# A change to a kernel

A Trainium2 kernel in raw Bass. Each change is traced through the code before it is run; then its result is given, and at the end why.

## The inputs

From the reference program:

~~~python
kernel_name = 'mk_decoder_postln_d2_seqx_r8_21abf2'
~~~

The reference program's inputs, by name, type and shape:

~~~text
x: float32 [2, 512, 128]
ctx_768: float32 [2, 77, 96]
mask_1x1xSxS2_bk0: bool [1, 1, 512, 77]
L0_attn_ln_g: float32 [128]
L0_attn_ln_b: float32 [128]
L0_attn_Wq: float32 [128, 128]
L0_attn_bq: float32 [128]
L0_attn_Wk: float32 [128, 128]
L0_attn_bk: float32 [128]
L0_attn_Wv: float32 [128, 128]
L0_attn_bv: float32 [128]
L0_attn_Wo: float32 [128, 128]
L0_attn_bo: float32 [128]
L0_xattn_ln_gamma: float32 [128]
L0_xattn_ln_beta: float32 [128]
L0_xattn_Wq: float32 [128, 1024]
L0_xattn_Wkv: float32 [96, 2048]
L0_xattn_Wo: float32 [1024, 128]
L0_xattn_bo: float32 [128]
L0_ffn_shared_w1: float32 [512, 128]
L0_ffn_shared_b1: float32 [512]
L0_ffn_shared_w2: float32 [128, 512]
L0_ffn_shared_b2: float32 [128]
L0_ffn_router_w: float32 [8, 128]
L0_ffn_router_b: float32 [8]
L0_ffn_spec_w1: float32 [8, 512, 128]
L0_ffn_spec_b1: float32 [8, 512]
L0_ffn_spec_w2: float32 [8, 128, 512]
L0_ffn_spec_b2: float32 [8, 128]
L1_attn_ln_w: float32 [128]
L1_attn_ln_b: float32 [128]
L1_attn_Wq: float32 [128, 128]
L1_attn_Wk: float32 [128, 128]
L1_attn_Wv: float32 [128, 256]
L1_attn_Wb: float32 [128, 4]
L1_attn_o_norm_w: float32 [64]
L1_attn_Wo: float32 [256, 128]
L1_xattn_Wq: float32 [128, 128]
L1_xattn_bq: float32 [128]
L1_xattn_Wk: float32 [96, 128]
L1_xattn_bk: float32 [128]
L1_xattn_Wv: float32 [96, 128]
L1_xattn_bv: float32 [128]
L1_xattn_Wo: float32 [128, 128]
L1_xattn_bo: float32 [128]
L1_xattn_ln_gamma: float32 [128]
L1_xattn_ln_beta: float32 [128]
L1_ffn_gate_w: float32 [8, 128]
L1_ffn_expert_gate: float32 [8, 352, 128]
L1_ffn_expert_up: float32 [8, 352, 128]
L1_ffn_expert_down: float32 [8, 128, 352]
L1_ffn_shared_gate: float32 [352, 128]
L1_ffn_shared_up: float32 [352, 128]
L1_ffn_shared_down: float32 [128, 352]
~~~

## The kernel

This version passes the check below. Parts that the changes do not touch are left out, as marked.

~~~python
import numpy as np
import concourse.bass as bass
from concourse import mybir
from contextlib import ExitStack
FP = mybir.dt.float32
U32 = mybir.dt.uint32
I32 = mybir.dt.int32
U8 = mybir.dt.uint8
F16 = mybir.dt.float16
ALU = mybir.AluOpType
ACT = mybir.ActivationFunctionType
AX = mybir.AxisListType
P = 128
B, S, D = 2, 512, 128
HT = S // P
NT = B * HT
CTX, CD = 77, 96
XH, XD = 16, 64
XI = XH * XD
E = 8
NE = E + 1
F0 = 512
# ... lines 23 to 25 left out
GH, GK, GV = 4, 32, 64
CH = 32
NC = S // CH
NM = HT * GH
EH = 16
EP = EH * CTX
EK = (EP + P - 1) // P
ARENA = 17600
XS, WS, HS = 2.0 ** 10, 2.0 ** 6, 2.0 ** 4
PASSES = ((0, 0), (0, 1), (1, 0))
WG = 3
MAGIC = float(0x5F3759DF)
COLS = ["a_g", "a_b", "a_bq", "a_bk", "a_bv", "x_g", "x_b", "d_g", "d_b", "e_bq", "d_on"]
ROWS = [("a_bo", 128), ("x_bo", 128), ("f_b2", 128), ("e_bq", 128), ("e_bk", 128), ("e_bv", 128),
        ("e_bo", 128), ("e_g", 128), ("e_b", 128), ("f_rb", 8)]
ROFF = {}
# ... lines 42 to 45 left out
RTOT = _o
TABS = [("ident", 128), ("head8", 128), ("low_incl", 32),
        ("blk_neg", 128), ("head4", GH), ("ehead", EH), ("iota", 8), ("vmask", EK * 144)]
TOFF = {}
# ... lines 50 to 53 left out
TTOT = _o
def program(nc, a):
    ctx = ExitStack()
    with ctx:
        def sb(name, shape, dt=FP):
            return ctx.enter_context(nc.sbuf_tensor(name, shape, dt))
        def sem(name):
            return ctx.enter_context(nc.semaphore(name))
        ps = ctx.enter_context(nc.psum_tensor("ps", [P, 8, 512], FP))
# ... lines 63 to 79 left out
        router = sb("router", [P, 2, E])
        wd = sb("wd", [P, 516])
        wdo = sb("wdo", [P, 2, 128])
        we = sb("we", [P, 2, 128])
        wekv = sb("wekv", [CD, 256])
        def tab(n):
            return tabs[:, TOFF[n][0]:TOFF[n][0] + TOFF[n][1]]
        def row(n):
            return rows[:, ROFF[n][0]:ROFF[n][0] + ROFF[n][1]]
        def col(n):
            return cols[:, COLS.index(n):COLS.index(n) + 1]
        ident = tab("ident")
        z = sb("z", [P, NT, D])
        xT = sb("xT", [P, B * S])
        res = sb("res", [P, NT, D])
        pre = sb("pre", [P, NT, D])
# ... lines 96 to 98 left out
        arena = sb("arena", [P, ARENA])
        hid = sb("hid", [P, 2, 4, 512])
        sm = sb("sm", [P, 512])
        idx = sb("idx", [P, HT, 8], U32)
# ... lines 103 to 105 left out
        class Carve:
            def __init__(self, room, size):
                self.at, self.room, self.size = 0, room, size
            def __call__(self, *dims):
                n = int(np.prod(dims))
                v = self.room[:, self.at:self.at + n]
                self.at += n
                assert self.at <= self.size, self.at
                names = " ".join(f"d{i}" for i in range(len(dims)))
                if len(dims) > 1:
                    v = v.rearrange(f"p ({names}) -> p {names}", **{f"d{i}": d for i, d in enumerate(dims) if i})
                return v
        cut = Carve(arena, ARENA)
        a_qkv = cut(3, B * S)
        a_kd, a_vd, a_vs = cut(S), cut(S), cut(S)
        a_prod, a_th, a_o = cut(B * S), cut(B * S), cut(B * S)
        cut = Carve(arena, ARENA)
        b_q = cut(8, 512)
        b_s = cut(3, XH * CTX)
        assert cut.at >= 3 * B * S + 3 * S + 3 * B * S
        b_kT = cut(8, B, 2, CTX)
        b_v = cut(B, XI)
        b_pT = cut(16, 128)
        b_oT = cut(2, XI).bitcast(F16).rearrange("p a (s c n) -> p a s c n", s=2, c=8)
        b_wo = cut(XI).bitcast(F16).rearrange("p (s c d) -> p s c d", s=2, c=8)
        cut = Carve(arena, ARENA)
        d_qk = cut(2, HT, 8, GK)
        d_r = cut(2, HT, GH, GV + GK)
        d_u = cut(2, HT, GH, GV)
        d_w = cut(2, HT, GH * GK)
        d_S = cut(NC, 2, GV)
        d_P = cut(2 * NM, CH)
        pbd = cut(2 * NM, 128)
        sbd = cut(2, 2, GH * GV)
        d_o = d_r.rearrange("p b t h w -> p (b t h w)")[:, 0:2 * HT * GH * GV].rearrange(
            "p (b t h w) -> p b t h w", b=2, t=HT, h=GH)
        d_sq = d_u
        inv_a = sb("inv_a", [P, CH * CH])
        inv_x = sb("inv_x", [P, CH * CH])
        inv_t = sb("inv_t", [P, 256])
        mbd = w1f[:, 0:2 * NM * 128].rearrange("p (m j) -> p m j", j=128)
        ybd = w2f[:, 0:2 * NM * 128].rearrange("p (m j) -> p m j", j=128)
        d_T = wx[:, 0:3072].rearrange("p (b w n) -> p b w n", b=2, w=3)
        d_wT = wx[:, 3072:4096].rearrange("p (b n) -> p b n", b=2)
        e_kv = sb("e_kv", [CTX, B, 272])
        e_k1 = xT[:, 0:B * CTX].rearrange("p (b k) -> p b k", b=B)
        flat = hid[:, :, :, :].rearrange("p a c n -> p (a c n)")
        e_sq = flat[0:CTX, 0:B * 128].rearrange("p (b n) -> p b n", b=B)
        e_kT = flat[:, 0:B * EK * P].rearrange("p (b n) -> p b n", b=B)
        cut = Carve(w1f, NE * F0)
        e_qs = cut(NT, D)
        e_q = cut(B, S)
        e_o = cut(2, D)
        e_oT = cut(2, D)
        e_pT = [cut(EK, P), w2f[:, B * EK * 144:B * EK * 144 + EK * P].rearrange("p (k n) -> p k n", k=EK)]
        e_vb = w2f[:, 0:B * EK * 144].rearrange("p (b k n) -> p b k n", b=B, k=EK)
        VB = -(-EK // 3)
        VG = [(b, k, min(k + 3, EK)) for b in range(B) for k in range(0, EK, 3)]
        FD = NE * 2 * F1
        FW = FD + NE * 3 * D
        f_gu = arena[:, 0:FD].bitcast(F16).rearrange("p (s e f) -> p s e f", s=2, e=NE)
        f_dn = arena[:, FD:FW].bitcast(F16).rearrange("p (s e f) -> p s e f", s=2, e=NE)
        assert FW + 3 * WG * 2 * F1 + B * S <= ARENA
        xs, hp = [], []
        for at_x, at_h, c in ((0, B * S, C0), (FW + 3 * WG * 2 * F1, FW, 3)):
            xs.append(arena[:, at_x:at_x + B * S].bitcast(F16).rearrange("p (b s n) -> p b s n", b=B, s=2))
            hp.append(arena[:, at_h:at_h + 1024 * c].bitcast(F16).rearrange(
                "p (a s c n) -> p a s c n", a=2, s=2, n=512))
        SPLITS = []
        for name, dst, w in (("w1", w1, F0), ("w2", w2, F0), ("f_gu", f_gu, 2 * F1), ("f_dn", f_dn, 3 * D)):
            for k in range(0, NE, WG):
                n = len(SPLITS)
                if n < 4:
                    stage = hid[:, n % 2, :, :].rearrange("p c n -> p (c n)")[:, 0:WG * w]
                elif n < 6:
                    o = FW + (n - 4) * WG * F0
                    stage = arena[:, o:o + WG * w]
                else:
# ... lines 184 to 188 left out
        def s(name):
            if name not in sems:
                sems[name] = sem(name)
            return sems[name]
        LOADS = [("x", res[:, :, :], a["x"].rearrange("(t p) d -> p t d", p=P)),
# ... lines 194 to 204 left out
                 ("fb1", fb1[:, :, :], a["fb1"]),
                 ("wd", wd[:, :], a["wd"]),
                 ("wdo", wdo[:, :, :], a["wdo"]),
                 ("we", we[:, :, :], a["we"]),
                 ("wekv", wekv[:, :], a["wekv"]),
                 ("spread", spread[:, :], a["spread"])]
        def need(eng, *names):
            for n in names:
                eng.wait_ge(s("in_" + n), 16)
        A, X, F, G, EX, H = range(6)
        def turn_bank(use, half):
            return {(EX, 0): 3, (EX, 1): 5, (H, 0): 5, (F, 0): 0}.get((use, half), 6 + half)
        def logit_bank(which, half):
            return (2, 4)[which] if half == 0 else 7
        FB = (0, 2, 6)
        EQ = (0, 6)
        EQT = (1, 7)
        def nth(use, half):
            return 2 * use + half + 1
        def tok(half):
            return slice(half * S, half * S + S)
        def til(half):
            return slice(half * HT, half * HT + HT)
        NI = NT + 3
        RING = []
# ... lines 230 to 236 left out
        RAT = {e: n for n, e in enumerate(RING)}
        def ring(n):
            return 3 + n % 3
        def ringed(kind, i, r):
            return 1 + sum(e[0] != "y" for e in RING[:RAT[(kind, i, r)]])
        def ring_free(eng, n):
            if n >= 3:
                kind, i, r = RING[n - 3]
                if kind == "y":
                    eng.wait_ge(s("b_yadd"), i + 1)
                else:
                    eng.wait_ge(s("b_ringed"), ringed(kind, i, r))
        rs = [sm[:, 48:64], sm[:, 448:464], sm[:, 464:480]]
        def r_l(half):
            return sm[:, 64 + 32 * half:96 + 32 * half].rearrange("p (t e) -> p t e", e=E)
        def r_e(half):
            return sm[:, 160 + 32 * half:192 + 32 * half].rearrange("p (t e) -> p t e", e=E)
        block = ctx.enter_context(nc.Block())
        @block.sync
        def _(sp):
            for name, dst, src in LOADS:
                sp.dma_start(dst, src).then_inc(s("in_" + name), 16)
            for n, (src, stage, _) in enumerate(SPLITS):
                if n in (2, 3, 9, 10, 11):
                    sp.wait_ge(s("w_split"), n - 1 if n < 6 else n - 2)
                if n == 4:
                    sp.wait_ge(s("b_yadd"), NT)
                if n == 6:
                    sp.wait_ge(s("d_sq"), HT)
                sp.dma_start(stage, src).then_inc(s("in_split%d" % n), 16)
            for half in range(2):
# ... lines 268 to 272 left out
        def _(pool):
# ... lines 274 to 277 left out
            def split_up(stage, high, low, done, turned=0):
                scale = wscale[:, 0:1].unsqueeze(1).to_broadcast(list(stage.shape))
                nc.gpsimd.tensor_tensor(high, stage, scale, ALU.mult)
                highs[0] += 1
                nc.gpsimd.tensor_tensor(stage, stage, scale, ALU.mult).then_inc(s("w_high"), 1)
                pool.wait_ge(s("w_high"), highs[0])
                if turned:
                    pool.wait_ge(s("d_oT_ps"), turned)
                nc.gpsimd.tensor_tensor(low, stage, high, ALU.subtract).then_inc(s(done), 1)
            def split(n):
                _, stage, dst = SPLITS[n]
                pool.wait_ge(s("in_split%d" % n), 16)
                split_up(stage, dst[:, 0], dst[:, 1], "w_split", 4 if n == 6 else 0)
# ... lines 291 to 294 left out
            def weigh(t):
                pool.wait_ge(s("b_rs"), t + 1)
                sc = b_s[:, t % 3, :].rearrange("p (h k) -> p h k", k=CTX)
                nc.gpsimd.tensor_tensor(sc, sc, rs[t % 3].unsqueeze(2).to_broadcast([P, XH, CTX]),
                                        ALU.mult).then_inc(s("b_prob"), 1)
# ... lines 300 to 367 left out
            for n in range(6 * NE):
                g, c = divmod(n, 3)
                w = F1C[c][1]
                pool.wait_ge(s("f_high"), n + 1)
                nc.gpsimd.tensor_tensor(hp[1][0:w, g % 2, 1, c, :], hid[0:w, g % 2, c, :],
                                        hp[1][0:w, g % 2, 0, c, :], ALU.subtract).then_inc(s("f_low"), 1)
        @block.scalar
        def _(act):
            def turn(use, half, g=None, b=None):
                act.wait_ge(s("turned"), nth(use, half))
                kw = dict(scale=col(g), bias=col(b)) if g else {}
                nc.scalar.activation(xT[:, tok(half)], ps[:, turn_bank(use, half), :], ACT.Identity, **kw).then_inc(
                    s("xT_ready"), 1)
            need(act, "cols")
            for half in range(2):
                turn(A, half, "a_g", "a_b")
                for j, bias in enumerate(("a_bq", "a_bk", "a_bv")):
                    act.wait_ge(s("a_qkv_ps"), 3 * half + j + 1)
                    nc.scalar.activation(a_qkv[:, j, tok(half)], ps[:, 3 * half + j, :], ACT.Identity,
# ... lines 387 to 392 left out
            for g in range(7):
                act.wait_ge(s("b_kv_ps"), g + 1)
                if g < 3:
                    w = min(3, 8 - 3 * g)
                    for k in range(2):
                        q = slice(XD * k, XD * k + XD)
                        ins = nc.scalar.activation(
                            b_kT[q, 3 * g:3 * g + w, :, k, :],
# ... lines 401 to 407 left out
            def b_exp(t):
                act.wait_ge(s("b_sub"), t + 1)
                nc.scalar.activation(b_s[:, t % 3, :], b_s[:, t % 3, :], ACT.Exp).then_inc(s("b_exp"), 1)
            def split_x(which, half):
                use = (F, H)[which]
                if (use, half) != (H, 0):
                    turn(use, half)
                act.wait_ge(s("xT_ready"), nth(use, half))
                nc.scalar.activation(xs[which][:, half, 0, :], xT[:, tok(half)], ACT.Copy, scale=XS).then_inc(
                    s("x_high"), 1)
            def r_exp(which, half):
                act.wait_ge(s("r_shift"), 2 * which + half + 1)
                nc.scalar.activation(r_e(half), r_e(half), ACT.Exp).then_inc(s("r_exp"), 1)
            turn(X, 0, "x_g", "x_b")
            for i in range(NI):
# ... lines 423 to 439 left out
                if i == NT + 1:
                    split_x(0, 0)
                if i < NT and i != HT - 1:
                    b_exp(i)
                if 2 <= i < NT + 2:
# ... lines 445 to 451 left out
            for half in range(2):
                for e in range(NE):
                    g = NE * half + e
                    if g == 0:
                        need(act, "fb1")
                        act.wait_ge(s("w_split"), 4)
                    if g >= 2:
                        act.wait_ge(s("c_y"), g - 1)
                    for c in range(C0 + 1):
                        if c < C0:
                            if g >= 2:
                                act.wait_ge(s("c_low"), C0 * (g - 2) + c + 1)
                            act.wait_ge(s("c_h_ps"), C0 * g + c + 1)
                            nc.scalar.activation(hid[:, g % 2, c, :], ps[:, c, :], ACT.Gelu_apprx_tanh,
                                                 bias=fb1[:, e, c:c + 1], scale=1.0 / (XS * WS)).then_inc(
                                s("c_h"), 1)
                        if c >= 1:
                            act.wait_ge(s("c_h"), C0 * g + c)
                            nc.scalar.activation(hp[0][:, g % 2, 0, c - 1, :], hid[:, g % 2, c - 1, :], ACT.Copy,
                                                 scale=HS).then_inc(s("c_high"), 1)
                    if g == 3:
                        split_x(0, 1)
                        r_exp(0, 1)
                    if g == 2 * NE - 3:
                        turn(G, 0, "d_g", "d_b")
                    if e == 1:
                        act.wait_ge(s("c_combT_ps"), half + 1)
                        nc.scalar.activation(combT[:, half, :], ps[0:E, 6 + half, :], ACT.Copy,
                                             scale=WS * HS).then_inc(s("c_combT"), 1)
            for half in range(2):
                if half == 1:
                    turn(G, 1, "d_g", "d_b")
                act.wait_ge(s("c_low"), C0 * (2 * NE - 1 + half))
                for t in range(HT):
                    act.wait_ge(s("d_qkv"), HT * half + t + 1)
                    nc.scalar.activation(hid[:, half, t, :], ps[:, 4 * half + t, :], ACT.Silu).then_inc(
                        s("d_silu"), 1)
                act.wait_ge(s("d_silu"), HT * half + HT)
                nc.scalar.activation(d_sq[:, half, :, :, :].rearrange("p t h w -> p t (h w)"),
                                     hid[:, half, :, 0:256], ACT.Square).then_inc(s("d_qksq"), 1)
                act.wait_ge(s("d_beta_ps"), half + 1)
                nc.scalar.activation(sm[:, 128 + 16 * half:144 + 16 * half], ps[:, 4 * half, 0:16], ACT.Tanh,
                                     scale=0.5).then_inc(s("d_tanh"), 1)
            act.wait_ge(s("e_kv_ps"), 1)
            nc.scalar.activation(e_kv[:, :, 0:256], ps[0:CTX, 3, :].rearrange("p (b n) -> p b n", b=B),
                                 ACT.Copy).then_inc(s("e_kv"), 1)
            for half in range(2):
                for w in range(3):
                    act.wait_ge(s("d_turn_ps"), 3 * half + w + 1)
                    nc.scalar.activation(d_T[:, half, w, :], ps[:, 4 * half + w, :], ACT.Copy).then_inc(
                        s("d_turn"), 1)
            act.wait_ge(s("d_ab"), 1)
            nc.scalar.activation(d_P.rearrange("p (b t) i -> p b t i", b=8),
                                 ps[:, :, 0:256].rearrange("p b (t w i) -> p b t w i", t=HT, w=2)[:, :, :, 1, :],
                                 ACT.Copy).then_inc(s("d_pt"), 1)
            act.wait_ge(s("e_kT_ps"), 1)
            nc.scalar.activation(e_k1, ps[:, 0, 0:B * CTX].rearrange("p (b k) -> p b k", b=B),
                                 ACT.Copy).then_inc(s("e_k1"), 1)
            for half in range(2):
                act.wait_ge(s("d_uw_ps"), half + 1)
                uw = ps[:, 4 * half:4 * half + 4, 0:384].rearrange("p t (h w) -> p t h w", h=GH)
                for t in range(HT):
                    nc.scalar.activation(d_u[:, half, t, :, :], uw[:, t, :, 0:GV], ACT.Copy)
                    ins = nc.scalar.activation(d_w[:, half, t, :].rearrange("p (h k) -> p h k", h=GH),
                                               uw[:, t, :, GV:96], ACT.Copy)
                ins.then_inc(s("d_uw"), 1)
            for n, half in enumerate((1, 0)):
                act.wait_ge(s("d_wT_ps"), n + 1)
                nc.scalar.activation(d_wT[:, half, :], ps[:, 4 * half, :], ACT.Copy).then_inc(s("d_wT"), 1)
            for t in range(HT):
                act.wait_ge(s("d_o_ps"), t + 1)
                o = ps[:, 6 + t % 2, :].rearrange("p (b n) -> p b n", b=2)
                nc.scalar.activation(d_o[:, :, t, :, :].rearrange("p b h w -> p b (h w)"), o, ACT.Copy)
                nc.scalar.activation(d_sq[:, :, t, :, :].rearrange("p b h w -> p b (h w)"), o,
                                     ACT.Square).then_inc(s("d_sq"), 1)
            def e_spread(groups):
                for n in groups:
                    b, k0, k1 = VG[n]
                    act.wait_ge(s("e_vb_ps"), n + 1)
                    nc.scalar.activation(e_vb[:, b, k0:k1, :],
                                         ps[:, 4 + n % 2, 0:144 * (k1 - k0)].rearrange("p (k n) -> p k n", n=144),
                                         ACT.Copy).then_inc(s("e_spread"), 1)
# ... lines 534 to 540 left out
            def e_queries(half):
                act.wait_ge(s("e_q_ps"), half + 1)
                nc.scalar.activation(e_q[:, half, :], ps[:, EQ[half], :], ACT.Copy).then_inc(s("e_q"), 1)
# ... lines 544 to 568 left out
            def f_high(n):
                g, c = divmod(n, 3)
                w = F1C[c][1]
                if n == 0:
                    act.wait_ge(s("w_split"), 12)
                act.wait_ge(s("f_h"), n + 1)
                if g >= 2:
                    act.wait_ge(s("f_y"), g - 1)
                nc.scalar.activation(hp[1][0:w, g % 2, 0, c, :], hid[0:w, g % 2, c, :], ACT.Copy).then_inc(
                    s("f_high"), 1)
            for n in range(6 * NE):
# ... lines 580 to 583 left out
                act.wait_ge(s("f_gate_ps"), n + 1)
                nc.scalar.activation(hid[0:w, g % 2, c, :], ps[0:w, FB[c], :], ACT.Silu,
                                     scale=1.0 / (XS * WS)).then_inc(s("f_silu"), 1)
                if n >= 1:
# ... lines 588 to 593 left out
        def _(dve):
            done = [0]
            def link(ins):
                done[0] += 1
                ins.then_inc(s("dve_chain"), 1)
                dve.wait_ge(s("dve_chain"), done[0])
            def inv_sqrt(v, y, w, last=False):
                link(nc.vector.tensor_scalar(y.bitcast(I32), v.bitcast(I32), -0.5, MAGIC, ALU.mult, ALU.add))
                link(nc.vector.tensor_tensor(w, y, y, ALU.mult))
                link(nc.vector.scalar_tensor_tensor(w, w, 0.375 ** 0.5, v, ALU.mult, ALU.mult))
                link(nc.vector.scalar_tensor_tensor(w, w, -1.25 / 0.375 ** 0.5, w, ALU.add, ALU.mult))
                link(nc.vector.scalar_tensor_tensor(y, w, 1.875, y, ALU.add, ALU.mult))
                link(nc.vector.tensor_tensor(w, y, y, ALU.mult))
                link(nc.vector.scalar_tensor_tensor(w, w, -0.5, v, ALU.mult, ALU.mult))
                ins = nc.vector.scalar_tensor_tensor(y, w, 1.5, y, ALU.add, ALU.mult)
                return ins if last else link(ins)
            def norm(src, dst, half):
                link(norm_sums(src, half))
                return norm_apply(src, dst, half)
            def norm_sums(src, half):
                norm_stats(src, half)
                return norm_root(half)
            def norm_stats(src, half):
                for t in range(HT * half, HT * half + HT):
                    ins = nc.vector.bn_stats(bn6[:, t, :], src[:, t, :])
                link(ins)
                for t in range(HT * half, HT * half + HT):
                    ins = nc.vector.bn_aggr(bn2[:, t, :], bn6[:, t, :])
                link(ins)
            def norm_root(half):
                v, w, y = rt[:, 0, 0:HT], rt[:, 1, 0:HT], rt[:, 2, 0:HT]
                link(nc.vector.tensor_scalar(v, bn2[:, til(half), 1], 1e-5, None, ALU.add))
                return inv_sqrt(v, y, w, last=True)
            def norm_apply(src, dst, half):
                y = rt[:, 2, 0:HT]
                for t in range(HT):
                    ins = nc.vector.tensor_scalar(dst[:, HT * half + t, :], src[:, HT * half + t, :],
                                                  bn2[:, HT * half + t, 0:1], y[:, t:t + 1],
                                                  ALU.subtract, ALU.mult)
                return ins
            def rowb(n, k):
                return row(n).unsqueeze(1).to_broadcast([P, k, ROFF[n][1]])
            def shift(which, half, extra):
                L, Ex = r_l(half), r_e(half)
                dve.wait_ge(s("r_logit"), 2 * which + half + 1)
                lp = ps[:, logit_bank(which, half), 0:HT * E].rearrange("p (t e) -> p t e", e=E)
                if extra is None:
                    link(nc.vector.tensor_copy(L, lp))
                else:
                    link(nc.vector.tensor_tensor(L, lp, rowb(extra, HT), ALU.add))
                m = sm[:, 300:304]
                link(nc.vector.tensor_reduce(m, L, AX.X, ALU.max))
                nc.vector.tensor_tensor(Ex, L, m.unsqueeze(2).to_broadcast([P, HT, E]),
                                        ALU.subtract).then_inc(s("r_shift"), 1)
# ... lines 648 to 702 left out
            def join(half, bank, name, n):
                dve.wait_ge(s(name), n)
                link(nc.vector.tensor_tensor(pre[:, til(half), :],
                                             ps[:, bank, :].rearrange("p (t d) -> p t d", t=HT),
                                             pre[:, til(half), :], ALU.add))
# ... lines 708 to 714 left out
            def low_x(which, half):
                dve.wait_ge(s("x_high"), 2 * which + half + 1)
                nc.vector.scalar_tensor_tensor(xs[which][:, half, 1, :], xT[:, tok(half)], XS,
                                               xs[which][:, half, 0, :], ALU.mult, ALU.subtract).then_inc(
                    s("x_low"), 1)
            def to_experts(half):
                norm_apply(pre, res, half).then_inc(s("z_ready"), 1)
                dve.wait_ge(s("z_ready"), nth(F, half))
                link(nc.vector.tensor_tensor(pre[:, til(half), :], res[:, til(half), :],
                                             rowb("f_b2", HT), ALU.add))
# ... lines 725 to 768 left out
            def gather(which, half, e, bank):
                for t in range(HT * half, HT * half + HT):
                    y = ps[:, bank, 128 * (t % HT):128 * (t % HT) + 128]
                    if e == 0:
                        ins = nc.vector.scalar_tensor_tensor(pre[:, t, :], y, 1.0 / (WS * HS), pre[:, t, :],
                                                             ALU.mult, ALU.add)
                    else:
                        ins = nc.vector.scalar_tensor_tensor(pre[:, t, :], y, comb[:, t, e - 1:e],
                                                             pre[:, t, :], ALU.mult, ALU.add)
                return ins
            def c_low(g):
                for c in range(C0):
                    dve.wait_ge(s("c_high"), C0 * g + c + 1)
                    nc.vector.scalar_tensor_tensor(hp[0][:, g % 2, 1, c, :], hid[:, g % 2, c, :], HS,
                                                   hp[0][:, g % 2, 0, c, :], ALU.mult,
                                                   ALU.subtract).then_inc(s("c_low"), 1)
            route(0, 0, 0.0)
            def twice(half):
                nc.vector.tensor_tensor(pre[:, til(half), :], res[:, til(half), :], res[:, til(half), :],
                                        ALU.add)
# ... lines 789 to 821 left out
            for half in range(2):
                v = hid[:, half, :, :]
                qk = v[:, :, 0:256].rearrange("p t (h k) -> p t h k", k=GK)
                beta = sm[:, 128 + 16 * half:144 + 16 * half]
                dve.wait_ge(s("d_qksq"), half + 1)
                sq = d_sq[:, half, :, :, :].rearrange("p t h w -> p (t h w)").rearrange(
                    "p (t h k) -> p t h k", t=HT, h=8)
# ... lines 829 to 863 left out
            link(nc.vector.tensor_scalar(inv_x[:, CH:CH * CH:2 * CH + 2], inv_a[:, CH:CH * CH:2 * CH + 2], -1.0,
                                         None, ALU.mult))
            def at(buf, off, *dims):
                row_len = int(np.prod(buf.shape[1:]))
                return bass.AP(tensor=buf[:, :].tensor, offset=off,
                               ap=[[row_len, P]] + [list(d) for d in dims])
# ... lines 870 to 887 left out
                        def piece(v, n):
                            buf, o, si, sk, sj, sg = v
                            if g > ni:
                                return at(buf, o + si * n, (sg, g), (sk, nk), (sj, nj))
                            return at(buf, o + sg * n, (si, ni), (sk, nk), (sj, nj))
# ... lines 893 to 913 left out
            def d_square_sums(t):
                dve.wait_ge(s("d_sq"), t + 1)
                return nc.vector.tensor_reduce(vv.rearrange("p (b t h) -> p b t h", b=2, t=HT)[:, :, t, :],
                                               d_sq[:, :, t, :, :], AX.X, ALU.add)
            def d_less_ws(t):
                dve.wait_ge(s("d_ws"), t + 1)
                u = d_u[:, :, t, :, :].rearrange("p b h w -> p b (h w)")
                nc.vector.tensor_tensor(u, u, ps[:, 4 + t % 2, :].rearrange("p (b n) -> p b n", b=2),
                                        ALU.subtract).then_inc(s("d_u"), 1)
# ... lines 923 to 999 left out
            def f_acc(g):
                dve.wait_ge(s("f_y"), g + 1)
                gather(1, g // NE, g % NE, 4 + g % 2).then_inc(s("f_acc"), 1)
                dve.wait_ge(s("f_acc"), g + 1)
                if g == NE or g == 2 * NE - 1:
                    link(norm_sums(pre, g // (NE + 1)))
                if g == NE + 1 or g == 2 * NE - 1:
                    norm_apply(pre, res, g // (NE + 2)).then_inc(s("out_ready"), 1)
# ... lines 1008 to 1030 left out
        def _(pe):
            mm = nc.tensor.matmul
            def turn(use, half, src):
                pe.wait_ge(s("z_ready"), nth(use, half))
                for t in range(HT):
                    ins = nc.tensor.transpose(ps[:, turn_bank(use, half), 128 * t:128 * t + 128],
                                              src[:, HT * half + t, :], ident)
                ins.then_inc(s("turned"), 1)
            need(pe, "tabs")
            for half in range(2):
# ... lines 1041 to 1044 left out
                for j in range(3):
                    mm(ps[:, 3 * half + j, :], wa[:, j, :], xT[:, tok(half)], start=True, stop=True).then_inc(
                        s("a_qkv_ps"), 1)
            for half in range(2):
                pe.wait_ge(s("a_prod"), half + 1)
                mm(ps[:, 3 * half, :], tab("head8"), a_prod[:, tok(half)], start=True, stop=True).then_inc(
                    s("a_gap"), 1)
            need(pe, "ctxT", "wxkv")
            for g in range(7):
# ... lines 1054 to 1064 left out
                if g == 1:
                    for half in range(2):
                        pe.wait_ge(s("a_o"), half + 1)
                        for t in range(HT):
                            ins = mm(ps[:, 3 * half + 1, 128 * t:128 * t + 128],
                                     a_o[:, S * half + 128 * t:S * half + 128 * t + 128], wa[:, 3, :],
                                     start=True, stop=True)
                        ins.then_inc(s("a_y"), 1)
            need(pe, "wxq")
            pe.wait_ge(s("b_kv"), 7)
            turn(X, 0, z)
            def b_queries(half):
                if half == 0:
                    pe.wait_ge(s("xT_ready"), nth(X, 0))
                for r in range(8):
                    n = RAT[("q", half, r)]
                    ring_free(pe, n)
                    mm(ps[:, ring(n), :], wxq[:, 128 * r:128 * r + 128], xT[:, tok(half)],
                       start=True, stop=True).then_inc(s("b_ring"), 1)
            def b_scores(t):
                if t % HT == 0:
                    pe.wait_ge(s("b_ringed"), ringed("q", t // HT, 7))
                if t >= 1:
                    pe.wait_ge(s("b_max"), t)
                for r in range(8):
                    ins = mm(ps[:, r // 3, 2 * CTX * (r % 3):2 * CTX * (r % 3 + 1)],
                             b_q[:, r, 128 * (t % HT):128 * (t % HT) + 128],
                             b_kT[:, r, t // HT, :, :].rearrange("p a k -> p (a k)"), start=True, stop=True)
                ins.then_inc(s("b_sc"), 1)
            def b_turn_p(t):
                pe.wait_ge(s("b_prob"), t + 1)
                for r in range(4):
                    n = RAT[("pT", t, r)]
                    ring_free(pe, n)
                    for j in range(4):
                        h = 4 * r + j
                        ins = nc.tensor.transpose(ps[0:CTX, ring(n), 128 * j:128 * j + 128],
                                                  b_s[:, t % 3, CTX * h:CTX * h + CTX], ident)
                    ins.then_inc(s("b_ring"), 1)
            def b_values(t):
                pe.wait_ge(s("b_ringed"), ringed("pT", t, 3))
                if t >= 1:
                    pe.wait_ge(s("b_low"), t)
                else:
                    pe.wait_ge(s("xT_ready"), nth(X, 1))
                for h in range(XH):
                    q, k = XD * (h % 2), 128 * (h // 2 % 4)
                    ins = mm(ps[q:q + XD, 6 + h // 8, k:k + 128], b_v[0:CTX, t // HT, XD * h:XD * h + XD],
                             b_pT[0:CTX, h, :], start=True, stop=True, tile_position=(0, q))
                ins.then_inc(s("b_pv"), 1)
            def b_project(t):
                n = RAT[("y", t, 0)]
                if t == 0:
                    pe.wait_ge(s("b_wo"), 1)
                ring_free(pe, n)
                pe.wait_ge(s("b_low"), t + 1)
                for k in range(8):
                    for i, (p, q) in enumerate(PASSES):
                        ins = mm(ps[:, ring(n), 0:128], b_oT[:, t % 2, p, k, :], b_wo[:, q, k, :],
                                 start=(k == 0 and i == 0), stop=(k == 7 and i == 2))
                ins.then_inc(s("b_ring"), 1)
            for i in range(NI):
# ... lines 1127 to 1141 left out
            def logits(which, half):
                pe.wait_ge(s("xT_ready"), nth(H if which else F, half))
                for t in range(HT):
                    ins = mm(ps[:, logit_bank(which, half), E * t:E * t + E],
                             xT[:, S * half + 128 * t:S * half + 128 * t + 128], router[:, which, :],
                             start=True, stop=True)
                ins.then_inc(s("r_logit"), 1)
            need(pe, "router", "fb2")
            logits(0, 0)
            def c_hidden(g, chunks=range(C0)):
                half, e = divmod(g, NE)
                if e == 0:
                    pe.wait_ge(s("x_low"), half + 1)
                    pe.wait_ge(s("w_split"), 3)
                for c in chunks:
                    if g >= 1:
                        pe.wait_ge(s("c_h"), C0 * (g - 1) + c + 1)
                    if g == 0 and c == 2:
                        pe.wait_ge(s("r_shift"), 1)
                    if g == 0 and c == 3:
                        pe.wait_ge(s("b_yadd"), NT)
                    for i, (p, q) in enumerate(PASSES):
                        ins = mm(ps[:, c, :], w1[:, p, e, 128 * c:128 * c + 128], xs[0][:, half, q, :],
                                 start=(i == 0), stop=(i == 2))
                    ins.then_inc(s("c_h_ps"), 1)
            def c_out(g):
                half, e = divmod(g, NE)
                pe.wait_ge(s("c_low"), C0 * (g + 1))
                if g < NE and g % WG == 0:
                    pe.wait_ge(s("w_split"), 4 + g // WG)
                if g >= 2:
                    pe.wait_ge(s("c_acc"), g - 1)
                for t in range(HT):
                    for c in range(C0):
                        for i, (p, q) in enumerate(PASSES):
                            ins = mm(ps[:, 4 + g % 2, 128 * t:128 * t + 128],
                                     hp[0][:, g % 2, p, c, 128 * t:128 * t + 128],
                                     w2[:, q, e, D * c:D * c + D],
                                     start=(c == 0 and i == 0), stop=(c == C0 - 1 and i == 2))
                ins.then_inc(s("c_y"), 1)
            def d_project(half):
                pe.wait_ge(s("xT_ready"), nth(G, half))
                if half == 0:
                    need(pe, "wd")
                    pe.wait_ge(s("c_h"), C0 * 2 * NE)
                for t in range(HT):
                    mm(ps[:, 4 * half + t, :], xT[:, S * half + 128 * t:S * half + 128 * t + 128],
                       wd[:, 0:512], start=True, stop=True).then_inc(s("d_qkv"), 1)
            def d_betas(half):
                pe.wait_ge(s("d_silu"), HT * half + 1)
                for t in range(HT):
                    ins = mm(ps[:, 4 * half, 4 * t:4 * t + 4],
                             xT[:, S * half + 128 * t:S * half + 128 * t + 128], wd[:, 512:516],
                             start=True, stop=True)
                ins.then_inc(s("d_beta_ps"), 1)
            c_hidden(0, (0, 1))
            b_project(NT - 1)
            for g in range(2 * NE + 1):
                if g < 2 * NE:
                    c_hidden(g, range(C0) if g else (2, 3))
                if g == 2 * NE:
                    d_project(0)
                if g >= 1:
                    c_out(g - 1)
                if g == 3:
                    turn(F, 1, res)
                    logits(0, 1)
                if g == 2 * NE - 4:
                    turn(G, 0, z)
                if g % NE == 1:
                    half = g // NE
                    if half < 2:
                        pe.wait_ge(s("r_comb"), half + 1)
                        for t in range(HT):
                            ins = nc.tensor.transpose(ps[0:E, 6 + half, 128 * t:128 * t + 128],
                                                      comb[:, HT * half + t, :], ident)
                        ins.then_inc(s("c_combT_ps"), 1)
                        pe.wait_ge(s("c_combT"), half + 1)
                        for t in range(HT):
                            ins = mm(ps[:, 6 + half, 128 * t:128 * t + 128],
                                     combT[:, half, 128 * t:128 * t + 128], fb2[:, :], start=True, stop=True)
                        ins.then_inc(s("c_b2"), 1)
            need(pe, "wdo")
            d_betas(0)
            turn(G, 1, z)
            d_project(1)
            d_betas(1)
            need(pe, "wekv", "spread")
            for b in range(B):
                ins = mm(ps[0:CTX, 3, 256 * b:256 * b + 256], ctxT[:, CTX * b:CTX * b + CTX], wekv[:, :],
                         start=True, stop=True)
            ins.then_inc(s("e_kv_ps"), 1)
            def d_turns(half):
                pe.wait_ge(s("d_norm"), half + 1)
                for w in range(3):
                    for t in range(HT):
                        src = (d_qk[:, half, t, 4:8, :], d_P[:, NM * half + GH * t:NM * half + GH * t + GH, :], d_qk[:, half, t, 0:4, :])[w]
                        ins = nc.tensor.transpose(ps[:, 4 * half + w, 128 * t:128 * t + 128], src, ident)
                    ins.then_inc(s("d_turn_ps"), 1)
            for half in range(2):
                d_turns(half)
                pe.wait_ge(s("d_turn"), 3 * half + 3)
                if half == 0:
                    pe.wait_ge(s("e_kv"), 1)
                for h in range(GH):
                    q = slice(GK * h, GK * h + GK)
                    for t in range(HT):
                        for c in range(4):
                            n = 128 * t + CH * c
                            ins = mm(ps[CH * c:CH * c + CH, 4 * half + h, 64 * t:64 * t + 64],
                                     d_T[q, half, 0, n:n + CH], d_T[q, half, 1:3, n:n + CH],
                                     start=True, stop=True, tile_position=(GK * h, CH * c))
                ins.then_inc(s("d_gram"), 1)
            pe.wait_ge(s("d_r"), 2)
            pe.wait_ge(s("e_kn"), 1)
            pe.wait_ge(s("d_ab"), 1)
            pe.wait_ge(s("d_pt"), 1)
            for b in range(B):
                ins = nc.tensor.transpose(ps[:, 0, CTX * b:CTX * b + CTX], e_kv[:, b, 0:128], ident[0:CTX, 0:CTX])
            ins.then_inc(s("e_kT_ps"), 1)
            pe.wait_ge(s("e_k1"), 1)
            pe.wait_ge(s("d_ybd"), 1)
            for half in range(2):
                for t in range(HT):
                    for h in range(GH):
                        ins = mm(ps[:, 4 * half + t, 96 * h:96 * h + 96], ybd[:, NM * half + HT * h + t, :],
                                 d_r[:, half, t, h, :], start=True, stop=True)
                ins.then_inc(s("d_uw_ps"), 1)
            def d_turn_w(half):
                for t in range(HT):
                    ins = nc.tensor.transpose(ps[:, 4 * half, 128 * t:128 * t + 128], d_w[:, half, t, :], ident)
                ins.then_inc(s("d_wT_ps"), 1)
            for half in range(2):
# ... lines 1275 to 1277 left out
                for c in (1, 2, 3, 0):
                    if half == 1 and c == 0:
                        pe.wait_ge(s("d_wT"), 1)
                    q = slice(CH * c, CH * c + CH)
                    for t in range(HT):
                        ins = mm(ps[:, 4 * half + c, 128 * t:128 * t + 128], d_w[q, half, t, :],
                                 d_qk[q, half, t, 4:8, :], start=True, stop=True, tile_position=(CH * c, 0))
                ins.then_inc(s("d_mt"), 1)
            pe.wait_ge(s("d_mbd"), 1)
            d_turn_w(0)
            pe.wait_ge(s("d_mbd"), 2)
            def d_new(n):
                t, c = divmod(n, 4)
                q = slice(CH * c, CH * c + CH)
                if n >= 2:
                    pe.wait_ge(s("d_state"), n - 1)
                for b in range(2):
                    for h in range(GH):
                        mm(ps[GK * h:GK * h + GK, 2 * (n % 2) + b, 0:GV], d_qk[q, b, t, 4 + h, :],
                           d_u[q, b, t, h, :], start=True, stop=False, tile_position=(CH * c, GK * h),
                           skip_group_check=True)
            def d_against_state(n):
                t, c = divmod(n, 4)
                if c == 0 and t >= 2:
                    pe.wait_ge(s("d_u"), t - 1)
                    pe.wait_ge(s("d_sq"), t - 1)
                pe.wait_ge(s("d_diag"), n + 1)
                for b in range(2):
                    ins = mm(ps[CH * c:CH * c + CH, 4 + t % 2, 256 * b:256 * b + 256],
                             d_wT[:, b, CH * n:CH * n + CH], sbd[:, n % 2, b, :],
                             start=(b == 0), stop=True, tile_position=(0, CH * c), skip_group_check=True)
                if c == 3:
                    ins.then_inc(s("d_ws"), 1)
                for b in range(2):
                    ins = mm(ps[CH * c:CH * c + CH, 6 + t % 2, 256 * b:256 * b + 256],
                             d_T[:, b, 2, CH * n:CH * n + CH], sbd[:, n % 2, b, :],
                             start=(b == 0), stop=False, tile_position=(0, CH * c), skip_group_check=True)
                ins.then_inc(s("d_against"), 1)
            def d_within(t):
                if t == 0:
                    pe.wait_ge(s("d_pbd"), 1)
                pe.wait_ge(s("d_u"), t + 1)
                for b in range(2):
                    for h in range(GH):
                        k = GV * (GH * b + h)
                        ins = mm(ps[:, 6 + t % 2, k:k + GV], pbd[:, NM * b + HT * h + t, :], d_u[:, b, t, h, :],
                                 start=False, stop=True, skip_group_check=True)
                ins.then_inc(s("d_o_ps"), 1)
            pe.wait_ge(s("d_wT"), 2)
            d_new(0)
            for n in range(NC - 1):
# ... lines 1329 to 1331 left out
                for b in range(2):
                    ins = mm(ps[:, 2 * (n % 2) + b, 0:GV], mbd[:, NM * b + HT * c + t, :], d_S[:, n, b, :],
                             start=False, stop=True, skip_group_check=True)
                ins.then_inc(s("d_step"), 1)
                if n + 1 < NC - 1:
                    d_new(n + 1)
                if n >= 1:
                    d_against_state(n - 1)
                if n >= 6 and c == 2:
                    d_within(t - 1)
            d_against_state(NC - 2)
            d_against_state(NC - 1)
            d_within(HT - 1)
            def e_values(groups):
                for n in groups:
                    b, k0, k1 = VG[n]
                    if n >= 2:
                        pe.wait_ge(s("e_spread"), n - 1)
                    for k in range(k0, k1):
                        ins = mm(ps[:, 4 + n % 2, 144 * (k - k0):144 * (k - k0) + 144],
                                 spread[:, 128 * k:128 * k + 128], e_kv[:, b, 128:272], start=True, stop=True)
                    ins.then_inc(s("e_vb_ps"), 1)
# ... lines 1354 to 1372 left out
            def e_queries(half):
                pe.wait_ge(s("e_qs"), half + 1)
                for t in range(HT):
                    ins = nc.tensor.transpose(ps[:, EQ[half], 128 * t:128 * t + 128], e_qs[:, HT * half + t, :],
                                              ident)
                ins.then_inc(s("e_q_ps"), 1)
# ... lines 1379 to 1394 left out
            for i in range(NT + 2):
# ... lines 1396 to 1435 left out
                if 2 <= i:
                    t = i - 2
                    pe.wait_ge(s("e_oT"), t + 1)
                    mm(ps[:, 6 + t % 2, 384:512], e_oT[:, t % 2, :], we[:, 1, :], start=True,
                       stop=True).then_inc(s("e_y"), 1)
            def f_hidden(g):
                half, e = divmod(g, NE)
# ... lines 1443 to 1501 left out
def kernel(**inputs):
# ... lines 1503 to 1541 left out
    for name, v in a.items():
        v = np.ascontiguousarray(v)
        arrays["in_" + name] = v
        args[name] = nc.dram_tensor("in_" + name, v.shape, mybir.dt.from_np(v.dtype), kind="ExternalInput").ap()
    args["out"] = nc.dram_tensor("out_x", (B * S, D), FP, kind="ExternalOutput").ap()
# ... lines 1547 to 1550 left out
~~~

## The check

Each version is built for the chip and then run in the instruction-level simulator with its race detector on. The run must end, and the outputs must be finite and agree with the reference within bounds. A version can fail by a data race, a semaphore race, a deadlock, NaN or inf, wrong values, a read of memory that it has not written, or a refusal by the build. The simulator fills memory that was never written with NaN and refuses most reads of bytes that still belong to an earlier tile.

## Change 1, to the kernel above

~~~diff
--- before.py
+++ after.py
@@ -147,6 +147,7 @@
         ybd = w2f[:, 0:2 * NM * 128].rearrange("p (m j) -> p m j", j=128)
         d_T = wx[:, 0:3072].rearrange("p (b w n) -> p b w n", b=2, w=3)
         d_wT = wx[:, 3072:4096].rearrange("p (b n) -> p b n", b=2)
+        QK, VS = slice(0, 256), slice(256, 512)
         e_kv = sb("e_kv", [CTX, B, 272])
         e_k1 = xT[:, 0:B * CTX].rearrange("p (b k) -> p b k", b=B)
         flat = hid[:, :, :, :].rearrange("p a c n -> p (a c n)")
@@ -482,13 +483,16 @@
                 if half == 1:
                     turn(G, 1, "d_g", "d_b")
                 act.wait_ge(s("c_low"), C0 * (2 * NE - 1 + half))
-                for t in range(HT):
-                    act.wait_ge(s("d_qkv"), HT * half + t + 1)
-                    nc.scalar.activation(hid[:, half, t, :], ps[:, 4 * half + t, :], ACT.Silu).then_inc(
-                        s("d_silu"), 1)
-                act.wait_ge(s("d_silu"), HT * half + HT)
-                nc.scalar.activation(d_sq[:, half, :, :, :].rearrange("p t h w -> p t (h w)"),
-                                     hid[:, half, :, 0:256], ACT.Square).then_inc(s("d_qksq"), 1)
+                for n, part in enumerate((QK, VS)):
+                    at = HT * (2 * half + n)
+                    for t in range(HT):
+                        act.wait_ge(s("d_qkv"), at + t + 1)
+                        nc.scalar.activation(hid[:, half, t, part], ps[:, 4 * half + t, part],
+                                             ACT.Silu).then_inc(s("d_silu"), 1)
+                    act.wait_ge(s("d_silu"), at + HT)
+                    if part == QK:
+                        nc.scalar.activation(d_sq[:, half, :, :, :].rearrange("p t h w -> p t (h w)"),
+                                             hid[:, half, :, QK], ACT.Square).then_inc(s("d_qksq"), 1)
                 act.wait_ge(s("d_beta_ps"), half + 1)
                 nc.scalar.activation(sm[:, 128 + 16 * half:144 + 16 * half], ps[:, 4 * half, 0:16], ACT.Tanh,
                                      scale=0.5).then_inc(s("d_tanh"), 1)
@@ -1184,11 +1188,14 @@
                 if half == 0:
                     need(pe, "wd")
                     pe.wait_ge(s("c_h"), C0 * 2 * NE)
-                for t in range(HT):
-                    mm(ps[:, 4 * half + t, :], xT[:, S * half + 128 * t:S * half + 128 * t + 128],
-                       wd[:, 0:512], start=True, stop=True).then_inc(s("d_qkv"), 1)
+                for part in QK, VS:
+                    for t in range(HT):
+                        mm(ps[:, 4 * half + t, part], xT[:, S * half + 128 * t:S * half + 128 * t + 128],
+                           wd[:, part], start=True, stop=True).then_inc(s("d_qkv"), 1)
+                    if part == QK and half == 1:
+                        d_betas(1)
             def d_betas(half):
-                pe.wait_ge(s("d_silu"), HT * half + 1)
+                pe.wait_ge(s("d_silu"), 2 * HT * half + 1)
                 for t in range(HT):
                     ins = mm(ps[:, 4 * half, 4 * t:4 * t + 4],
                              xT[:, S * half + 128 * t:S * half + 128 * t + 128], wd[:, 512:516],
@@ -1225,7 +1232,6 @@
             d_betas(0)
             turn(G, 1, z)
             d_project(1)
-            d_betas(1)
             need(pe, "wekv", "spread")
             for b in range(B):
                 ins = mm(ps[0:CTX, 3, 256 * b:256 * b + 256], ctxT[:, CTX * b:CTX * b + CTX], wekv[:, :],
~~~

### Trace

1. Hunks in order.
   - The setup adds `QK, VS = slice(0, 256), slice(256, 512)`.
   - The ACT hunk splits each Silu from PSUM bank `4 * half + t` to `hid[:, half, t, :]` into a QK pass over four tiles and a VS pass over four tiles. `d_silu` now rises by 8 per half. The Square that increments `d_qksq` moves between the passes.
   - `d_project` splits each 512-column matmul into QK for t = 0..3 and then VS for t = 0..3. `d_qkv` rises by 8 per half, and for half 1 `d_betas(1)` is called between the passes.
   - `d_betas` now waits for `2 * HT * half + 1`.
   - The later call `d_betas(1)` is removed.

2. Names and shapes. `QK` and `VS` are set in `program` before the block functions run, and the printed lines bind neither again. `d_betas` is a local function defined after `d_project`, but it exists before `d_project(0)` is called. `part == QK` compares slices and is true only for the first. `wd` is [P, 516], so `wd[:, 256:512]` lies inside it. Each matmul output is 256 fp32 columns, 1 KiB in one bank, which is legal. `hid[:, half, :, QK]` has the same elements as the old `0:256`.

3. Counts. For half 0, ACT has `at` = 0 then 4, and waits `d_qkv` 1..8. For half 1 `at` = 8 then 12, and it waits 9..16. PE emits eight increments per half, so the final value is 16 on both sides. `d_silu` reaches 4 before the first Square, 8 at the end of half 0, 12 before the second Square and 16 at the end. `d_betas(0)` waits for 1 and `d_betas(1)` for 9. The value 9 is the first QK Silu of half 1, on bank 4.

4. Can this cycle? ACT half 0 needs `d_qkv` 8, which PE supplies without waiting for ACT's Silu. ACT then needs `d_beta_ps` 1, from `d_betas(0)`, which needs only `d_silu` 1. For half 1 PE issues QK four times, reaching `d_qkv` 12, and waits for `d_silu` 9. ACT can supply that, because `d_qkv` 9 is already covered. PE then runs the betas and VS, and ACT goes on to 16. The last wait is `d_beta_ps` 2, which was incremented before VS. No cycle forms.

5. Does `d_qksq` still cover what DVE reads? Formerly `d_qksq` followed all Silus of the half; now it follows only the QK Silus. After `dve.wait_ge(s("d_qksq"), half + 1)` the printed line reads `d_sq`, which is made from QK alone. The V columns of `v` are used in lines left out. ACT waits for `d_silu` at `at + HT` in the VS pass too, before the Tanh, so `d_tanh` covers V. Which wait precedes the V read is not printed, so this stays open and carries no weight.

6. Do the start flags lose data? `d_betas(1)` writes bank 4, columns 0..15, and then VS with t = 0 writes bank 4, columns 256..511, with `start=True`. The Trainium skill's PSUM page says that such a matmul clears bits, not data, over the whole bank. No group here adds onto an earlier one, so the beta values stay. The Tanh reads columns 0..15 after `d_beta_ps` 2 and after the VS Silu of bank 4, so PE's VS write of that bank is done. Values come out right if the accesses are orderly.

7. Are the accesses orderly by bank? Half 0 by hand on bank 0. PE: `mm(ps[:, 0, 0:256])` with `d_qkv` = 1, then banks 1, 2, 3 with 2, 3, 4, then `mm(ps[:, 0, 256:512])`. Between the first and fifth there is no wait in `d_project`. ACT: after `d_qkv` 1 it reads `ps[:, 0, 0:256]`. The fifth matmul does not wait for `d_silu` 1. So TensorE may write bank 0 while ScalarE reads bank 0, on all 128 partitions. The columns are disjoint, but the PSUM page gives the rule by bank and quadrant: two engines in one bank × quadrant at the same time raise `PSUM_COLLISION`, disjoint columns included.

8. Does anything else order that pair? The waits ahead of it are `c_h` 72 for PE and `c_low` 68 for ACT, and both precede the first QK matmul. The `xT_ready` wait comes before the loop as well. A slow ACT, for example one still waiting for `c_low` 68 or still doing its last Copy, would read bank 0 while the VS matmul runs. The same holds for the middle trip: VS with t = 2 writes bank 2 with no wait for `d_silu` 3. In the old order one matmul filled the bank and PE did not return to it until `d_silu` said that the read was over.

9. Half 1 by hand. The wait inside `d_betas(1)` gives `d_silu` 9, so only bank 4's QK read is finished. VS with t = 0 on bank 4 is therefore ordered after that read. VS with t = 1 writes bank 5 while ACT may be reading `ps[:, 5, 0:256]`, which ends only at `d_silu` 10. Banks 6 and 7 (`d_silu` 11 and 12) are the same. Here ACT starts bank 5 just as PE leaves the wait, so the two streams run close together: PE has four tiny matmuls and one 256-column matmul before it reaches bank 5.

10. A further place is `d_betas(0)`, which runs after `c_out(17)`. It waits for `d_silu` 1 and writes bank 0, columns 0..15. Before, value 1 meant that all of bank 0 had been read. Now it means QK only, and ACT's VS Silu of bank 0 is the fifth. `c_out(17)` takes time but waits on `c_low` and `c_acc`, neither of which follows the VS Silu. This is a second unordered pair on bank 0. The beta columns 0..15 themselves lie in QK, so their overwrite is ordered after `d_silu` 1.

11. The removed call took the place of nothing else. `e_kv_ps` writes bank 3 after `d_project(1)`, whose `d_betas(1)` waits for `d_silu` 9. That comes after the whole of half 0 on ACT, including the VS Silu of bank 3, so it is closed by that wait.

12. Weighing. Counts, operands, values and progress all hold. The order between ACT's QK read of a bank and PE's VS write to that bank is missing on banks 0 to 3 in half 0 and 5 to 7 in half 1, and `d_betas(0)` adds another. By bytes none of these overlap, so a detector that looked only at bytes would let them through. The check names a bank conflict among data races, and the printed code elsewhere keeps engines apart by whole bank. The forecast is a PSUM bank conflict, first met at VS with t = 0 in bank 0 or at the first pair that overlaps.

Verdict before the run: it fails with a data race (chance of passing: 21 in 100).

### Result

The version failed with a data race.

~~~text
PsumBankConflict: PSUM bank conflict (core 0): Activation READ(ps) and the earlier PE WRITE(ps) both use PSUM bank 0, partitions 0-31, and nothing orders them: the earlier instruction is PE instruction #1645 and engine Activation is only synchronized with PE instructions through #1641.
Prior Instruction I-5234 :  PE Matmult out=[dt.float32@ps_set+256:[[4096, 128], [1, 256]]] in=[dt.float32@wd_set+256:[[516, 128], [1, 256]], dt.float32@xT_set:[[1024, 128], [1, 128]]] start_tensor_calc=True stop_tensor_calc=True tile_size=(128, 128) tile_position=(0, 0)  update:S[d_qkv]++1
Current Instruction I-964 : ACT Activation wait:S[d_qkv]>=1 out=[dt.float32@hid_set:[[4096, 128], [1, 256]]] in=[dt.float32@ps_set:[[4096, 128], [1, 256]], 0, 1, 0] func=ActivationFunctionType.Silu  update:S[d_silu]++1
~~~

## Trying a fix

Steps 7 to 9 found this: PE #1645 is the fifth matmul of `d_project(0)`, columns 256..511 of bank 0, while the Activation has only waited `d_qkv` 1, that is, through #1641. Each VS matmul must wait for its bank's QK Silu; step 10's `d_betas(0)` needs `d_silu` 5.

~~~diff
--- before.py
+++ after.py
@@ -1191,4 +1191,6 @@
                 for part in QK, VS:
                     for t in range(HT):
+                        if part == VS:
+                            pe.wait_ge(s("d_silu"), 2 * HT * half + t + 1)
                         mm(ps[:, 4 * half + t, part], xT[:, S * half + 128 * t:S * half + 128 * t + 128],
                            wd[:, part], start=True, stop=True).then_inc(s("d_qkv"), 1)
@@ -1196,5 +1198,5 @@
                         d_betas(1)
             def d_betas(half):
-                pe.wait_ge(s("d_silu"), 2 * HT * half + 1)
+                pe.wait_ge(s("d_silu"), HT * (half + 1) + 1)
                 for t in range(HT):
                     ins = mm(ps[:, 4 * half, 4 * t:4 * t + 4],
~~~

VS waits for `d_silu` 1..4 and 9..12, each the QK read of the same bank. `d_betas` waits for 5 and 9: the VS read of bank 0 and the QK read of bank 4. The QK Silus need only `d_qkv` and `c_low` 68, neither of which follows a new wait, so no cycle forms. What remains is a left-out read of the V columns, which likely follows `d_tanh` because it needs beta. That risk is small. Chance of passing: 87 in 100.

The patched version passed the check.

The run confirms the two edits together; neither was tested alone, and the patched version was not run on a chip. It cures the fault: both passes and the early Square stay. Given up is PE's VS pass, and `d_betas(0)`, running ahead of ACT's reads. "The QK Silus need only `d_qkv` and `c_low` 68" is false for half 1: they follow `c_low` 72, `turn(G, 1, ...)` and the Tanh of half 0. So is "neither of which follows a new wait": PE raises `d_qkv` 9 to 12 after its new waits of half 0. No cycle forms even so, because those waits, up to `d_silu` 5, are for Silus of half 0, which ACT runs before any of these. The V-read remark guesses at left-out lines.

## Why change 1 failed

The rule is the checker's, stated in its message: two engines that use one PSUM bank and the same partitions must be ordered, even where their columns differ. Before the change one 512-column matmul filled each bank, and PE came back to bank 0 or 4 in `d_betas`, behind `d_silu` 1 or 5, the Silu of the whole bank. A chip is exposed too: the Trainium skill's PSUM page measures `PSUM_COLLISION` and wrong reads for a TensorE write against a ScalarE read in one bank and quadrant, disjoint columns included.

The trace in hindsight. The forecast was right, for the right cause. Step 7 decided it, by following bank 0 through the fifth matmul. Step 8's example is false: "one still waiting for `c_low` 68". `c_out(16)` makes PE wait for `c_low` 4 × 17 = 68 before `d_project(0)`, so that value is already reached; the order is missing all the same, because nothing holds the fifth matmul for `d_silu` 1. Step 10's second pair, `d_betas(0)` against the fifth Silu on bank 0, was not reported, since the run stopped at the first; the patched version orders it by `d_silu` 5. Step 12 is false where it says that the check names a bank conflict among data races: the printed check lists a data race and does not mention banks, and only the result shows that a bank conflict counts as one. Step 5's question of V reads rested on left-out lines; the passing run reported no race there.

To carry over. When one matmul into a PSUM bank is split into passes over several banks, check that each later write to a bank is ordered against the other engine's reads of it wherever they share a quadrant, since disjoint columns do not separate the accesses. Check too whether an old wait count, such as `d_silu` 1, still stands for the read of the whole bank.
